# A change to a kernel

A Trainium2 kernel in raw Bass. Each change is traced through the code before it is run; then its result is given, and at the end why.

## The inputs

From the reference program:

~~~python
kernel_name = 'mk_xattn_seq_d4_seqx_r4_e0c585'
~~~

The reference program's inputs, by name, type and shape:

~~~text
x: float32 [8, 256, 256]
ctx_1024: float32 [8, 256, 256]
mask_Bx1x1xS2_if1: int32 [8, 1, 1, 256]
mask_Bx1xSxS2_if1: int32 [8, 1, 256, 256]
L0_xattn_sa_wq: float32 [256, 256]
L0_xattn_sa_bq: float32 [256]
L0_xattn_sa_wk: float32 [256, 256]
L0_xattn_sa_bk: float32 [256]
L0_xattn_sa_wv: float32 [256, 256]
L0_xattn_sa_bv: float32 [256]
L0_xattn_sa_wo: float32 [256, 256]
L0_xattn_sa_bo: float32 [256]
L0_xattn_ca_wq: float32 [256, 256]
L0_xattn_ca_bq: float32 [256]
L0_xattn_ca_wk: float32 [256, 256]
L0_xattn_ca_bk: float32 [256]
L0_xattn_ca_wv: float32 [256, 256]
L0_xattn_ca_bv: float32 [256]
L0_xattn_ca_wo: float32 [256, 256]
L0_xattn_ca_bo: float32 [256]
L0_xattn_ffn_w1: float32 [1024, 256]
L0_xattn_ffn_b1: float32 [1024]
L0_xattn_ffn_w2: float32 [256, 1024]
L0_xattn_ffn_b2: float32 [256]
L0_xattn_ln1_g: float32 [256]
L0_xattn_ln1_b: float32 [256]
L0_xattn_ln2_g: float32 [256]
L0_xattn_ln2_b: float32 [256]
L0_xattn_ln3_g: float32 [256]
L0_xattn_ln3_b: float32 [256]
L1_xattn_e_wq: float32 [256, 256]
L1_xattn_e_wk: float32 [256, 256]
L1_xattn_e_wv: float32 [256, 256]
L1_xattn_e_wm: float32 [256, 256]
L1_xattn_e_w1: float32 [256, 512]
L1_xattn_e_w2: float32 [512, 256]
L1_xattn_e_g1: float32 [256]
L1_xattn_e_b1: float32 [256]
L1_xattn_e_g2: float32 [256]
L1_xattn_e_b2: float32 [256]
L1_xattn_d_wq0: float32 [256, 256]
L1_xattn_d_wk0: float32 [256, 256]
L1_xattn_d_wv0: float32 [256, 256]
L1_xattn_d_wm0: float32 [256, 256]
L1_xattn_d_wq1: float32 [256, 256]
L1_xattn_d_wk1: float32 [256, 256]
L1_xattn_d_wv1: float32 [256, 256]
L1_xattn_d_wm1: float32 [256, 256]
L1_xattn_d_w1: float32 [256, 512]
L1_xattn_d_w2: float32 [512, 256]
L1_xattn_d_g0: float32 [256]
L1_xattn_d_b0: float32 [256]
L1_xattn_d_g1: float32 [256]
L1_xattn_d_b1: float32 [256]
L1_xattn_d_g2: float32 [256]
L1_xattn_d_b2: float32 [256]
L2_xattn_sa_ln_g: float32 [256]
L2_xattn_sa_ln_b: float32 [256]
L2_xattn_sa_in_w: float32 [768, 256]
L2_xattn_sa_in_b: float32 [768]
L2_xattn_sa_out_w: float32 [256, 256]
L2_xattn_sa_out_b: float32 [256]
L2_xattn_ca_q_ln_g: float32 [256]
L2_xattn_ca_q_ln_b: float32 [256]
L2_xattn_ca_kv_ln_g: float32 [256]
L2_xattn_ca_kv_ln_b: float32 [256]
L2_xattn_ca_in_w: float32 [768, 256]
L2_xattn_ca_in_b: float32 [768]
L2_xattn_ca_out_w: float32 [256, 256]
L2_xattn_ca_out_b: float32 [256]
L2_xattn_moe_ln_g: float32 [256]
L2_xattn_moe_ln_b: float32 [256]
L2_xattn_router_w: float32 [8, 256]
L2_xattn_router_b: float32 [8]
L2_xattn_e_fc1_w: float32 [8, 1024, 256]
L2_xattn_e_fc1_b: float32 [8, 1024]
L2_xattn_e_fc2_w: float32 [8, 256, 1024]
L2_xattn_e_fc2_b: float32 [8, 256]
L3_xattn_mmha_wq: float32 [256, 256]
L3_xattn_mmha_wq_b: float32 [256]
L3_xattn_mmha_wk: float32 [256, 256]
L3_xattn_mmha_wk_b: float32 [256]
L3_xattn_mmha_wv: float32 [256, 256]
L3_xattn_mmha_wv_b: float32 [256]
L3_xattn_mmha_wo: float32 [256, 256]
L3_xattn_mmha_wo_b: float32 [256]
L3_xattn_mha_wq: float32 [256, 256]
L3_xattn_mha_wq_b: float32 [256]
L3_xattn_mha_wk: float32 [256, 256]
L3_xattn_mha_wk_b: float32 [256]
L3_xattn_mha_wv: float32 [256, 256]
L3_xattn_mha_wv_b: float32 [256]
L3_xattn_mha_wo: float32 [256, 256]
L3_xattn_mha_wo_b: float32 [256]
L3_xattn_ln1_g: float32 [256]
L3_xattn_ln1_b: float32 [256]
L3_xattn_ln2_g: float32 [256]
L3_xattn_ln2_b: float32 [256]
L3_xattn_ln3_g: float32 [256]
L3_xattn_ln3_b: float32 [256]
L3_xattn_ffn_w1: float32 [256, 1024]
L3_xattn_ffn_b1: float32 [1024]
L3_xattn_ffn_w2: float32 [1024, 256]
L3_xattn_ffn_b2: float32 [256]
~~~

## The kernel

This version passes the check below. Parts that the changes do not touch are left out, as marked.

~~~python
from contextlib import ExitStack
import numpy as np
import concourse.bass as bass
from concourse import mybir
F32 = mybir.dt.float32
F32R = mybir.dt.float32r
BF16 = mybir.dt.bfloat16
I32 = mybir.dt.int32
U32 = mybir.dt.uint32
ALU = mybir.AluOpType
ACT = mybir.ActivationFunctionType
AX = mybir.AxisListType
P = 128
B = 8
S = 256
D = 256
NT = S // P
NF = D // P
H = 16
DH = D // H
NE = 8
FE = 1024
# ... lines 23 to 27 left out
class Signal:
    def __init__(self, nc, ctx, name):
        self.sem = ctx.enter_context(nc.semaphore(name))
        self.base = 0
        self.per = 0
    def begin(self, per):
        self.per = per
    def end(self, n=B):
        self.base += self.per * n
        self.per = 0
    def at(self, b, k):
        return self.sem, b * self.per + (self.base + k)
def for_sequences(eng, body):
    body(0, 0, True, False)
    with eng.Fori(0, (B - 2) // 2) as i:
# ... lines 43 to 48 stand in the diff
          ("L1df", 2 * 2 * NF * D), ("L2s", 4 * NF * D), ("L2c", 4 * NF * D)] + \
         [(f"E{e}", 2 * 4 * NF * D) for e in range(NE)] + \
         [("L3s", 4 * NF * D), ("L3c", 4 * NF * D), ("L3f", 2 * 4 * NF * D)]
GOFF = {}
_o = 0
for _n, _c in GROUPS:
    GOFF[_n] = _o
    _o += _c
WCOLS = _o
GSIZE = dict(GROUPS)
GINDEX = {n: i for i, (n, _) in enumerate(GROUPS)}
ROWS = {"L0s": ["L0_xattn_sa_bv", "L0_xattn_sa_bo", "L0_xattn_ln1_g", "L0_xattn_ln1_b"],
        "L0c": ["L0_xattn_ca_bv", "L0_xattn_ca_bo", "L0_xattn_ln2_g", "L0_xattn_ln2_b"],
# ... lines 62 to 98 left out
class Core:
    def __init__(self, nc, ctx, d):
        self.nc, self.d = nc, d
        sb = lambda n, s, t=F32: ctx.enter_context(nc.sbuf_tensor(n, s, t))
# ... lines 103 to 106 left out
        self.rows = [sb(f"rows{i}", [P, MAXROWS, D]) for i in range(2)]
# ... lines 108 to 118 left out
    def s(self, name):
        if name not in self.sig:
            self.sig[name] = Signal(self.nc, self.ctx, name)
        return self.sig[name]
    def begin(self, **per):
        for n, k in per.items():
            self.s(n).begin(k)
        self.begun = list(per)
        return [self.s(n) for n in per]
# ... lines 128 to 133 left out
def load_group(core, pool, name):
    nc, d = core.nc, core.d
    g = GINDEX[name]
    par = g % 2
# ... lines 138 to 140 left out
    if name in ROWS and name != "E0":
        nr = len(ROWS[name])
        src = d["rows"][ROFF[name]:ROFF[name] + nr, :].partition_broadcast(P)
        pool.dma_start(core.rows[par][:, 0:nr, :], src).then_inc(core.s("rows_in").sem, 16)
# ... lines 145 to 152 left out
    for c in range(n):
# ... lines 154 to 160 left out
        if name in ("L0s", "L0c", "L2s", "L2c", "L3s", "L3c") and c == 0:
            sc = core.s("w_scaled")
            pool.tensor_scalar(st, st, DH ** -0.5, None, ALU.mult).then_inc(sc.sem, 1)
# ... lines 164 to 168 left out
        pool.tensor_tensor(wl[:, a:z], st, wh[:, a:z].bitcast(F32), ALU.subtract).then_inc(split.sem, 1)
# ... lines 170 to 175 left out
    par = GINDEX[name] % 2
# ... lines 177 to 181 left out
def project_features(pe, out, wh, wl, off, width, xh, xl, tiles, n=S):
# ... lines 183 to 202 left out
class Source:
    def __init__(self, core, ctx, tag, kind, ln=None, state=None, dram=None):
        nc = core.nc
        sb = lambda n, s, t=F32: ctx.enter_context(nc.sbuf_tensor(f"{core.phase}_{tag}_{n}", s, t))
        self.core, self.tag, self.ln, self.state, self.dram = core, tag, ln, state, dram
# ... lines 208 to 214 left out
            self.mv = sb("mv", [P, NT, 2])
            self.lnv = sb("lnv", [P, NT])
            self.rstd = sb("rstd", [P, NT])
        per = {f"{tag}_in": NT if ln else 1, f"{tag}_turned": 1, f"{tag}_hi": NF if ln else 1, f"{tag}_lo": 1}
# ... lines 219 to 223 left out
        self.per = per
    def sg(self, n):
        return self.core.s(f"{self.tag}_{n}")
    def load(self, sp, b):
        if self.dram is None:
            return
        if self.ln:
            sp.wait_ge(*self.sg("in").at(b, 0))
            sp.dma_start(self.raw[:, :, :], self.dram[:, bass.ds(NT * b, NT), :]).then_inc(self.sg("load").sem, 16)
        else:
            sp.wait_ge(*self.sg("turned").at(b, 0))
            sp.dma_start(self.x_in[:, :, :], self.dram[:, bass.ds(NT * b, NT), :]).then_inc(self.sg("in").sem, 16)
# ... lines 236 to 239 left out
    def dve_stats(self, v, b):
# ... lines 241 to 250 left out
        v.wait_ge(*self.sg("rstd").at(b, 0))
        v.sem_inc(self.sg("aggr").sem, 1)
        for t in range(NT):
            v.bn_aggr(self.mv[:, t, :], self.stats[:, t, :]).then_inc(self.sg("mv").sem, 1)
    def act_rstd(self, a, b):
        if self.ln is None:
            return
        a.wait_ge(*self.sg("mv").at(b, NT))
        a.activation(self.lnv[:, :], self.mv[:, :, 1], ACT.Ln, bias=self.core.eps[:, 0:1]).then_inc(self.sg("lnv").sem, 1)
        a.wait_ge(*self.sg("lnv").at(b, 1))
        a.wait_ge(*self.sg("in").at(b, 0))
        a.activation(self.rstd[:, :], self.lnv[:, :], ACT.Exp, scale=-0.5).then_inc(self.sg("rstd").sem, 1)
    def dve_norm(self, v, b):
        if self.ln is None:
            return
        v.wait_ge(*self.sg("rstd").at(b, 1))
        v.wait_ge(*self.sg("turned").at(b, 0))
        for t in range(NT):
            v.tensor_scalar(self.x_in[:, t, :], self.src(b, t), self.mv[:, t, 0:1], self.rstd[:, t:t + 1],
                            ALU.subtract, ALU.mult).then_inc(self.sg("in").sem, 1)
    def pe_turn(self, pe, b, out):
        pe.wait_ge(*self.sg("in").at(b, self.sg("in").per))
        turn(pe, self.core, out, self.x_in).then_inc(self.sg("turned").sem, 1)
    def act_hi(self, a, b, src, used):
        a.wait_ge(*self.sg("turned").at(b, 1))
        if self.ln is None:
            a.wait_ge(*used.at(b, 0))
            a.activation(self.xh[:, :, :], src, ACT.Copy).then_inc(self.sg("hi").sem, 1)
            return
        a.wait_ge(*self.sg("lo").at(b, 0))
        for f in range(NF):
            a.activation(self.full[:, f, :], src[:, f, :], ACT.Identity, bias=self.core.col(self.ln[1], f),
                         scale=self.core.col(self.ln[0], f)).then_inc(self.sg("full").sem, 1)
    def dve_lo(self, v, b, src, used):
# ... lines 285 to 293 left out
        v.wait_ge(*self.sg("hi").at(b, 1))
        v.tensor_tensor(self.xl[:, :, :], self.full[:, :, :], self.xh[:, :, :].bitcast(F32), ALU.subtract
                        ).then_inc(self.sg("lo").sem, 1)
class Finish:
    def __init__(self, core, ctx, kind, rows, bias, g, state):
        nc = core.nc
        sb = lambda n, s, t=F32: ctx.enter_context(nc.sbuf_tensor(f"{core.phase}_fin_{n}", s, t))
        self.core, self.kind, self.rows, self.bias, self.g, self.state = core, kind, rows, bias, g, state
        self.y = sb("y", [P, NT, D])
        self.z = sb("z", [P, NT, D]) if kind != "pre" else None
        if kind != "pre":
            self.stats = sb("stats", [P, NT, 6])
# ... lines 306 to 329 stand in the diff
        if self.kind == "post":
            v.tensor_tensor(self.y[:, :, :], self.y[:, :, :], x, ALU.add).then_inc(s("fin_y").sem, 1)
            v.wait_ge(*s("fin_y").at(b, 1))
        for t in range(NT):
            v.bn_stats(self.stats[:, t, :], self.y[:, t, :]).then_inc(s("fin_stats").sem, 1)
        v.wait_ge(*s("fin_stats").at(b, NT))
        v.sem_inc(s("fin_aggr").sem, 1)
        for t in range(NT):
            v.bn_aggr(self.mv[:, t, :], self.stats[:, t, :]).then_inc(s("fin_mv").sem, 1)
    def act_rstd(self, a, b):
        s = self.core.s
        if self.kind == "pre":
            return
        a.wait_ge(*s("fin_mv").at(b, NT))
        a.activation(self.lnv[:, :], self.mv[:, :, 1], ACT.Ln, bias=self.core.eps[:, 0:1]).then_inc(s("fin_lnv").sem, 1)
        a.wait_ge(*s("fin_lnv").at(b, 1))
        a.activation(self.rstd[:, :], self.lnv[:, :], ACT.Exp, scale=-0.5).then_inc(s("fin_rstd").sem, 1)
    def dve_norm(self, v, b):
# ... lines 348 to 367 stand in the diff
        core.phase = name
        sb = lambda n, s, t=F32: ctx.enter_context(nc.sbuf_tensor(f"{name}_{n}", s, t))
        wh, wl, rows = weights_of(core, name)
        w_at = lambda m: m * NF * D
        q = Source(core, ctx, "q", kind, **q_src)
        kv = Source(core, ctx, "kv", kind, **kv_src) if kv_src else q
        cross = kv is not q
        G8 = H // NF
        qh = [sb(f"qh{i}", [P, NF, S], F32R) for i in range(2)]
        ql = [sb(f"ql{i}", [P, NF, S], F32R) for i in range(2)]
        k2 = sb("k2", [P, NF, 2, S], F32R)
        kh, kl = k2[:, :, 0, :], k2[:, :, 1, :]
        kx = sb("kx", [P, NF, 2, G8, S], F32R)
        vx = [sb(f"vx{i}", [P, NT, H // 2, 2, 2 * DH]) for i in range(2)]
        e = sb("e", [P, 2, NT, 2, S])
        et = sb("et", [P, G8, NT, S])
# ... lines 384 to 391 left out
        fin = Finish(core, ctx, kind, rows, 1, g, core.X)
# ... lines 393 to 396 left out
        U = H // 2
# ... lines 398 to 400 left out
        core.begin(**q.per, **(kv.per if cross else {}), **fin.per,
# ... lines 402 to 404 left out
                   out_psum=1, mask_in=16 if mask in ("self", "keys") else 0, mask_b=1)
        s = core.s
        NEG = s("neg").per // U
        M = bank(core, 7)
        O = bank(core, 6)
# ... lines 410 to 416 left out
        with nc.Block() as block:
            @block.sync
            def _(sp):
                def kx_dma(b, ft):
                    for i in range(G8):
                        r = slice(DH * i, DH * (i + 1))
                        sp.dma_start(kx[r, ft, :, i, :].bitcast(F32), k2[r, ft, :, :].bitcast(F32)).then_inc(s(f"kx{ft}").sem, 16)
                def inputs(b):
# ... lines 425 to 427 left out
                    if mask == "self" or mask == "keys":
                        sp.wait_ge(*s("mask_b").at(b, 0))
                        src = (core.d["mask_self"][:, bass.ds(NT * b, NT), :] if mask == "self" else
                               core.d["mask_keys"][bass.ds(b, 1), :].partition_broadcast(P))
                        sp.dma_start(mi[:, :, :], src).then_inc(s("mask_in").sem, 16)
                def body(b, par, first, last):
                    if not last:
                        inputs(b + 1)
                        nb = b + 1
                        sp.wait_ge(*s("kh").at(nb, NF))
                        sp.wait_ge(*s("kl").at(nb, NF))
                        sp.wait_ge(*s("scores").at(b, U // NF))
                        kx_dma(nb, 0)
                        sp.wait_ge(*s("scores").at(b, U))
                        kx_dma(nb, 1)
                inputs(0)
                sp.wait_ge(*s("kh").at(0, NF))
                sp.wait_ge(*s("kl").at(0, NF))
                sp.wait_ge(kx_zero.sem, kx_zero.base + 2)
# ... lines 447 to 450 left out
            def _(pool):
                pool.memset(kx[:, 1, :, :, :].bitcast(F32), 0.0).then_inc(kx_zero.sem, 1)
                pool.memset(vx[0][:, :, :, :, :], 0.0).then_inc(vx_zero.sem, 1)
                pool.memset(vx[1][:, :, :, :, :], 0.0).then_inc(vx_zero.sem, 1)
                if nxt:
                    load_group(core, pool, nxt)
            @block.tensor
            def _(pe):
                def scores(b, par, u):
# ... lines 460 to 471 left out
                    elif not (isinstance(b, int) and b == 0):
                        pe.wait_ge(*s("exps").at(b - 1, NE_ * (U - 1)))
# ... lines 474 to 501 left out
                def pv(b, par, ft):
                    pe.wait_ge(*s("et_v").at(b, ETN * (U // NF) * (ft + 1)))
                    pe.wait_ge(*s("et_a").at(b, ETN * (U // NF) * (ft + 1)))
# ... lines 505 to 524 left out
                def out_proj(b):
                    pe.wait_ge(*s("oh").at(b, 1))
                    pe.wait_ge(*s("ol").at(b, 1))
                    project_tokens(pe, M, wh, wl, w_at(3), oh, ol).then_inc(s("out_psum").sem, 1)
                def split_done(src, b):
                    pe.wait_ge(*src.sg("lo").at(b, 1))
                    pe.wait_ge(*src.sg("hi").at(b, src.sg("hi").per))
# ... lines 532 to 547 left out
                def body(b, par, first, last):
                    for u in range(U):
# ... lines 550 to 576 left out
                        if not last:
                            if u == 3:
                                if not first:
                                    pe.wait_ge(*s("fin_read").at(b - 1, 1))
# ... lines 581 to 601 left out
                pe.wait_ge(*s("fin_read").at(B - 2, 1))
                turn_rcp(B - 1)
                pe.wait_ge(*s("rt").at(B - 1, 1))
                out_proj(B - 1)
            @block.scalar
            def _(a):
                def exps(b, par, u, t):
                    if t == 0:
# ... lines 610 to 614 left out
                        elif not (isinstance(b, int) and b == 0):
                            a.wait_ge(*s("et_psum").at(b - 1, U - 1))
                    n = keys_of[t]
                    for h in range(2):
                        hd = 2 * u + h
                        a.activation(e[:, u % 2, t, h, 0:n], SC[u % 2][:, t, h, 0:n], ACT.Exp,
                                     bias=neg[:, u % 2, t, h:h + 1],
                                     accum_out=den[:, par, t, hd:hd + 1]).then_inc(s("exps").sem, 1)
                def copy_et(b, u):
# ... lines 624 to 629 left out
                    if mask == "causal":
                        a.activation(et[:, i, 0, :], ET[:, 1, 0, :], ACT.Copy).then_inc(s("et_a").sem, 1)
                        a.activation(et[:, i, 1, P:S], ET[:, 1, 1, P:S], ACT.Copy).then_inc(s("et_a").sem, 1)
                    else:
                        a.activation(et[:, i, :, :], ET[:, 1, :, :], ACT.Copy).then_inc(s("et_a").sem, 1)
                def copy_rt(b):
                    a.wait_ge(*s("rt_psum").at(b, 1))
                    a.wait_ge(*s("on").at(b, 0))
                    a.activation(rt[:, :, :], M, ACT.Copy).then_inc(s("rt").sem, 1)
                def hi_q(b, par):
                    a.wait_ge(*s("q_psum").at(b, 1))
                    for f in range(NF):
                        dst = qh[par][:, f, :]
                        a.activation(dst, M[:, f, :], ACT.Identity, bias=bq(f)).then_inc(s("qh").sem, 1)
                def hi_k(b):
# ... lines 645 to 647 left out
                    for f in range(NF):
                        a.activation(kh[:, f, :], M[:, f, :], ACT.Identity, bias=bk(f)).then_inc(s("kh").sem, 1)
                def body(b, par, first, last):
# ... lines 651 to 688 left out
            def _(v):
                def maxes(b, u):
                    v.wait_ge(*s("scores").at(b, u + 1))
                    if mask == "causal":
                        for t in range(NT):
                            v.tensor_reduce(neg[:, u % 2, t, :], SC[u % 2][:, t, :, 0:keys_of[t]], AX.X, ALU.max,
                                            negate=True).then_inc(s("neg").sem, 1)
                    else:
                        v.tensor_reduce(neg[:, u % 2, :, :], SC[u % 2], AX.X, ALU.max,
                                        negate=True).then_inc(s("neg").sem, 1)
                def copy_et(b, u):
# ... lines 700 to 705 left out
                    if mask == "causal":
                        v.tensor_copy(et[:, i, 0, :], ET[:, 0, 0, :]).then_inc(s("et_v").sem, 1)
                        v.tensor_copy(et[:, i, 1, P:S], ET[:, 0, 1, P:S]).then_inc(s("et_v").sem, 1)
                    else:
                        v.tensor_copy(et[:, i, :, :], ET[:, 0, :, :]).then_inc(s("et_v").sem, 1)
                def recips(b, par):
                    v.wait_ge(*s("exps").at(b, NE_ * U))
# ... lines 713 to 719 left out
                def normalise(b):
# ... lines 721 to 723 left out
                    v.tensor_tensor(on[:, :, :], O, rt[:, :, :], ALU.mult).then_inc(s("on").sem, 1)
                    v.wait_ge(*s("on").at(b, 1))
                    v.wait_ge(*s("out_psum").at(b, 0))
                    v.tensor_copy(oh[:, :, :], on[:, :, :]).then_inc(s("oh").sem, 1)
                    v.wait_ge(*s("oh").at(b, 1))
                    v.tensor_tensor(ol[:, :, :], on[:, :, :], oh[:, :, :].bitcast(F32), ALU.subtract).then_inc(s("ol").sem, 1)
                def lo_q(b, par):
                    v.wait_ge(*s("qh").at(b, NF))
                    for f in range(NF):
                        v.scalar_tensor_tensor(ql[par][:, f, :], M[:, f, :], bq(f), qh[par][:, f, :].bitcast(F32),
                                               ALU.add, ALU.subtract).then_inc(s("ql").sem, 1)
                def lo_k(b):
# ... lines 736 to 738 left out
                    for f in range(NF):
                        v.scalar_tensor_tensor(kl[:, f, :], M[:, f, :], bk(f), kh[:, f, :].bitcast(F32),
                                               ALU.add, ALU.subtract).then_inc(s("kl").sem, 1)
                def spread_v(b, par):
                    v.wait_ge(*s("v_psum").at(b, 1))
                    src = M.rearrange("p t (g x d) -> p t g x d", x=2, d=DH)
                    bv = rows[:, 0, :].rearrange("p (g x d) -> p g x d", x=2, d=DH)
                    for x in range(2):
                        v.tensor_tensor(vx[par][:, :, :, x, x * DH:(x + 1) * DH], src[:, :, :, x, :],
                                        bv[:, :, x, :].unsqueeze(1).broadcast_to([P, NT, H // 2, DH]), ALU.add
                                        ).then_inc(s("vx").sem, 1)
                def convert_mask(b, par):
                    if mask in ("self", "keys"):
                        v.wait_ge(*s("mask_in").at(b, 16))
                        v.tensor_scalar(mb[par][:, :, :], mi[:, :, :], 0.0, MASKED, ALU.is_equal, ALU.mult
                                        ).then_inc(s("mask_b").sem, 1)
                def body(b, par, first, last):
                    for u in range(U):
                        if u == 0 and not first:
                            recips(b - 1, 1 - par)
                        if u == 3 and not first:
# ... lines 760 to 769 stand in the diff
                            if u == 4:
                                lo_k(b + 1)
                            if u == 5 and cross:
# ... lines 773 to 778 stand in the diff
                            copy_et(b - 1, U - 1)
                        if not last:
                            if u == 0:
                                kv.dve_stats(v, b + 1)
                                kv.dve_norm(v, b + 1)
                            if u == 2 and cross:
                                q.dve_stats(v, b + 1)
                            if u == 3 and cross:
                                q.dve_norm(v, b + 1)
                            if u == 3:
                                convert_mask(b + 1, 1 - par)
                        if not first:
                            if u == 1:
                                normalise(b - 1)
                            if u == 4:
                                fin.dve_norm(v, b - 1)
# ... lines 795 to 813 left out
                recips(B - 1, 1)
                copy_et(B - 1, U - 1)
                normalise(B - 1)
                fin.dve_read(v, B - 1, M, s("out_psum"), 1)
                fin.dve_norm(v, B - 1)
        kx_zero.base += 2
        vx_zero.base += 2
        core.end()
def hidden_bank(core, j):
    return core.psum[:, j, :].rearrange("p (a n) -> p a n", a=2)
def feed_forward(core, name, src, hidden, b1, kind, bias, g, state, nxt):
    nc = core.nc
    with ExitStack() as ctx:
        core.phase = name
        sb = lambda n, s, t=F32: ctx.enter_context(nc.sbuf_tensor(f"{name}_{n}", s, t))
        wh, wl, rows = weights_of(core, name)
        q = Source(core, ctx, "q", kind, **src)
# ... lines 831 to 848 stand in the diff
                    load_group(core, pool, nxt)
            @block.tensor
            def _(pe):
                def turn_q(b):
                    pe.wait_ge(*q.sg("lo").at(b, 0))
                    q.pe_turn(pe, b, M)
                def hidden_of(b):
# ... lines 856 to 882 stand in the diff
                            for f in (2 * j, 2 * j + 1):
# ... lines 884 to 931 stand in the diff
LB = P + P // LD
def linear_attention(core, name, q_src, kv_src, g, state, nxt):
    nc = core.nc
    with ExitStack() as ctx:
        core.phase = name
        sb = lambda n, s, t=F32: ctx.enter_context(nc.sbuf_tensor(f"{name}_{n}", s, t))
        wh, wl, rows = weights_of(core, name)
        w_at = lambda m: m * NF * D
        q = Source(core, ctx, "q", "inner", **q_src)
        kv = Source(core, ctx, "kv", "inner", **kv_src) if kv_src else q
        cross = kv is not q
        fin = Finish(core, ctx, "inner", rows, None, g, state)
        ex = sb("ex", [P, NF, S])
        rl = sb("rl", [P, NF, S])
        exk = sb("exk", [P, NT, D])
        rlk = sb("rlk", [P, NT, D])
        qe = [sb(f"qe{i}", [P, NF, S]) for i in range(2)]
# ... lines 949 to 960 left out
        M, QB, KB, VB, TM = (bank(core, i) for i in (7, 0, 1, 2, 6))
# ... lines 962 to 965 left out
        with nc.Block() as block:
            @block.sync
            def _(sp):
                sp.nop()
            @block.gpsimd
            def _(pool):
                if nxt:
                    load_group(core, pool, nxt)
            @block.tensor
            def _(pe):
# ... lines 976 to 978 left out
                def turn_q(b):
                    if not (isinstance(b, int) and b == 0):
                        free(kv, b - 1)
                    q.pe_turn(pe, b, M)
# ... lines 983 to 1014 left out
                def turn_message(b):
                    pe.wait_ge(*s("ms").at(b, NT))
                    pe.wait_ge(*s("fin_read").at(b, 0))
                    turn(pe, core, TM, ms).then_inc(s("mt_psum").sem, 1)
                def out_proj(b):
                    pe.wait_ge(*s("ml").at(b, 1))
                    project_tokens(pe, TM, wh, wl, w_at(3), mh, ml).then_inc(s("out_psum").sem, 1)
                def body(b, par, first, last):
# ... lines 1023 to 1045 left out
            def _(a):
                def used(src):
                    return s("v_psum") if src is kv else s("q_psum")
                def phi_parts(b, src, psum, ex_, rl_, n):
# ... lines 1050 to 1052 left out
                    a.activation(rl_[:, :, :], psum, ACT.Relu).then_inc(s(f"{n}_rl").sem, 1)
                def front(b):
                    q.act_hi(a, b, M, used(q))
                    if cross:
                        kv.act_hi(a, b, M, used(kv))
                    phi_parts(b, q, QB, ex, rl, "q")
                def message_hi(b):
                    a.wait_ge(*s("mt_psum").at(b, 1))
                    a.wait_ge(*s("out_psum").at(b, 0))
                    a.activation(mh[:, :, :], TM, ACT.Copy).then_inc(s("mh").sem, 1)
                def body(b, par, first, last):
                    if not last:
                        front(b + 1)
# ... lines 1066 to 1071 stand in the diff
                phi_parts(0, kv, KB, exk, rlk, "k")
                for_sequences(a, body)
            @block.vector
            def _(v):
                def used(src):
                    return s("v_psum") if src is kv else s("q_psum")
                def phi(b, out, ex_, rl_, n):
                    v.wait_ge(*s(f"{n}_rl").at(b, 1))
                    v.wait_ge(*s(f"{n}_ex").at(b, 1))
                    v.scalar_tensor_tensor(out[:, :, :], ex_[:, :, :], 1.0, rl_[:, :, :], ALU.min, ALU.add
                                           ).then_inc(s(f"{n}e").sem, 1)
                def phi_k(b):
                    v.wait_ge(*s("kv_psum").at(b, 0))
# ... lines 1085 to 1094 left out
                def message(b):
                    v.wait_ge(*s("msg_psum").at(b, 1))
                    v.wait_ge(*s("zr").at(b, 0))
                    v.tensor_scalar(z[:, :, :, :], MS[:, :, :, P:LB], 1e-6, None, ALU.add).then_inc(s("z").sem, 1)
# ... lines 1099 to 1108 left out
                def message_lo(b):
                    v.wait_ge(*s("mh").at(b, 1))
                    v.tensor_tensor(ml[:, :, :], TM, mh[:, :, :].bitcast(F32), ALU.subtract).then_inc(s("ml").sem, 1)
                def body(b, par, first, last):
# ... lines 1113 to 1146 left out
def load_expert(core, pool, e, par):
# ... lines 1148 to 1155 left out
    pool.dma_start(core.rows[par][:, 0:1, :],
                   d["rows"][bass.ds(ROFF["E0"] + e, 1), :].partition_broadcast(P)).then_inc(s("xw_row").sem, 16)
    for c in range(STAGES - 1):
        bring(c)
    for c in range(n):
# ... lines 1161 to 1168 left out
        pool.tensor_tensor(wl[:, a:z], st, wh[:, a:z].bitcast(F32), ALU.subtract).then_inc(s("xw_split").sem, 1)
    pool.wait_ge(*s("xw_row").at(e, 16))
def gates(core, ctx, nxt_unused=None):
    nc = core.nc
    sb = lambda n, s, t=F32: ctx.enter_context(nc.sbuf_tensor(f"moe_{n}", s, t))
# ... lines 1174 to 1176 left out
    with ExitStack() as inner:
        sb = lambda n, s, t=F32: inner.enter_context(nc.sbuf_tensor(f"moe_{n}", s, t))
# ... lines 1179 to 1195 left out
        M, L = bank(core, 7), bank(core, 6)
        one = s("gate_step")
        base = one.base
        with nc.Block() as block:
            @block.gpsimd
            def _(pool):
                load_expert(core, pool, 0, 0)
            @block.tensor
            def _(pe):
                def body(b, par, first, last):
                    if not first:
                        pe.wait_ge(*q.sg("lo").at(b, 0))
                    q.pe_turn(pe, b, M)
                    pe.wait_ge(*q.sg("lo").at(b, 1))
                    pe.wait_ge(*s("lg").at(b, 0))
                    for t in range(NT):
                        for k in range(NF):
                            m = three_pass(pe, L[:, t, 0:NE], q.xh[:, k, t * P:(t + 1) * P],
                                           q.xl[:, k, t * P:(t + 1) * P], rh[:, k, :], rl[:, k, :],
                                           k == 0, k == NF - 1)
                    m.then_inc(s("lg_psum").sem, 1)
# ... lines 1217 to 1219 left out
            def _(a):
                def body(b, par, first, last):
                    q.act_rstd(a, b)
                    q.act_hi(a, b, M, None)
                    cols = bass.ds(b * S, S)
                    a.wait_ge(*q.sg("hi").at(b, 1))
                    a.wait_ge(*q.sg("lo").at(b, 1))
                    a.sem_inc(s("split_seen").sem, 1)
                    a.activation(xah[:, :, cols], q.xh[:, :, :].bitcast(F32), ACT.Copy).then_inc(s("xa_h").sem, 1)
                    a.activation(xal[:, :, cols], q.xl[:, :, :].bitcast(F32), ACT.Copy).then_inc(s("xa_l").sem, 1)
# ... lines 1230 to 1234 left out
            def _(v):
                def body(b, par, first, last):
                    q.dve_stats(v, b)
                    q.dve_norm(v, b)
                    v.wait_ge(*s("xa_h").at(b, 0))
                    v.wait_ge(*s("xa_l").at(b, 0))
                    q.dve_lo(v, b, M, s("lg_psum"))
                    v.wait_ge(*s("lg_psum").at(b, 1))
                    v.tensor_tensor(lg[:, bass.ds(NT * b, NT), :], L[:, :, 0:NE],
                                    core.router_b[:, :].unsqueeze(1).broadcast_to([P, NT, NE]), ALU.add
                                    ).then_inc(s("lg").sem, 1)
# ... lines 1246 to 1253 left out
                v.wait_ge(*s("lg").at(B - 1, 1))
# ... lines 1255 to 1276 left out
def experts(core, nxt):
    nc = core.nc
    s = core.s
    core.phase = "moe"
    with ExitStack() as ctx:
# ... lines 1282 to 1286 left out
        sb = lambda n, s, t=F32: ctx.enter_context(nc.sbuf_tensor(f"moe_{n}", s, t))
        HT = FE // P
        NB = HT // 2
        act = sb("gelu", [P, HT, S])
        hh = [sb(f"hid_hi{i}", [P, HT, S], F32R) for i in range(2)]
        hl = [sb(f"hid_lo{i}", [P, HT, S], F32R) for i in range(2)]
        y = sb("y", [P, NT, D])
        b1e = sb("b1e", [P, HT])
        core.begin(hid_psum=NB, gelu=HT, hid_hi=NB, hid_lo=NB, out_psum=1, y=1, mixed=NT)
        O = bank(core, 6)
        with nc.Block() as block:
            @block.gpsimd
            def _(pool):
                def body(e, par, first, last):
                    if last:
                        pool.wait_ge(*s("mixed").at(B * (NE - 1), 0))
                        pool.wait_ge(*s("xw_split").at(NE - 1, GSIZE["E0"] // CHUNK))
                        load_group(core, pool, nxt)
                    else:
                        if not first:
                            pool.wait_ge(*s("mixed").at(B * e, 0))
                        load_expert(core, pool, e + 1, 1 - par)
                for_sequences(pool, body)
            @block.tensor
            def _(pe):
                def expert(e, ep, first_e, last_e):
                    wh, wl = core.wh[ep], core.wl[ep]
                    def hidden_of(b):
                        n = B * e + b
                        pe.wait_ge(*s("gelu").at(n, 0))
                        for j in range(NB):
                            cols = bass.ds(b * S, S)
                            o = hidden_bank(core, j)
                            for i, f in enumerate((2 * j, 2 * j + 1)):
                                for k in range(NF):
                                    a = k * FE + f * P
                                    m = three_pass(pe, o[:, i, :], wh[:, a:a + P], wl[:, a:a + P],
                                                   xah[:, k, cols], xal[:, k, cols], k == 0, k == NF - 1)
                            m.then_inc(s("hid_psum").sem, 1)
                    def body(b, par, first, last):
                        if not last:
                            hidden_of(b + 1)
                        n = B * e + b
                        pe.wait_ge(*s("hid_lo").at(n, NB))
                        pe.wait_ge(*s("y").at(n, 0))
                        project_tokens(pe, O, wh, wl, NF * FE, hh[par], hl[par], HT).then_inc(s("out_psum").sem, 1)
# ... lines 1333 to 1337 left out
            def _(a):
                def expert(e, ep, first_e, last_e):
                    a.wait_ge(*s("gelu").at(B * e, 0))
# ... lines 1341 to 1344 left out
                    def body(b, par, first, last):
                        n = B * e + b
                        a.wait_ge(*s("hid_lo").at(n, 0))
                        for j in range(NB):
                            a.wait_ge(*s("hid_psum").at(n, j + 1))
                            for f in (2 * j, 2 * j + 1):
                                a.activation(act[:, f, :], hidden_bank(core, j)[:, f % 2, :], ACT.Gelu,
                                             bias=b1e[:, f:f + 1]
                                             ).then_inc(s("gelu").sem, 1)
# ... lines 1354 to 1357 left out
            def _(v):
                def expert(e, ep, first_e, last_e):
                    def splits(b, par):
                        n = B * e + b
                        for j in range(NB):
                            t = slice(2 * j, 2 * j + 2)
                            v.wait_ge(*s("gelu").at(n, 2 * (j + 1)))
                            v.tensor_copy(hh[par][:, t, :], act[:, t, :]).then_inc(s("hid_hi").sem, 1)
                            v.wait_ge(*s("hid_hi").at(n, j + 1))
                            v.tensor_tensor(hl[par][:, t, :], act[:, t, :], hh[par][:, t, :].bitcast(F32),
                                            ALU.subtract).then_inc(s("hid_lo").sem, 1)
                    def body(b, par, first, last):
# ... lines 1370 to 1390 left out
def program(nc, d):
    with ExitStack() as ctx:
        core = Core(nc, ctx, d)
        s = core.s
        sb = lambda n, sh, t=F32: ctx.enter_context(nc.sbuf_tensor(n, sh, t))
        core.eps = sb("eps", [P, 1])
        core.blocks = sb("blocks", [P, LB])
        core.router_w = sb("router_w", [P, NF, NE])
        core.router_b = sb("router_b", [P, NE])
        core.iota = sb("iota", [P, NE])
        core.raw_sems = [s(f"w_raw{i}") for i in range(STAGES)]
        with nc.Block() as block:
            @block.sync
            def _(sp):
                for dst, src in ((core.X[:, :, :], d["x"]), (core.cols[:, :], d["cols"]), (core.ident[:, :], d["ident"]),
                                 (core.tri[:, :], d["tri"]), (core.blocks[:, :], d["blocks"]),
                                 (core.router_w[:, :, :], d["router_w"]),
                                 (core.router_b[:, :], d["router_b"].partition_broadcast(P)),
                                 (core.iota[:, :], d["iota"].partition_broadcast(P))):
                    sp.dma_start(dst, src).then_inc(s("first_loads").sem, 16)
                sp.wait_ge(s("first_loads").sem, 8 * 16)
            @block.gpsimd
            def _(pool):
                load_group(core, pool, "L0s")
            @block.vector
            def _(v):
                v.memset(core.eps[:, :], EPS).then_inc(s("set_up").sem, 1)
                v.wait_ge(s("first_loads").sem, 8 * 16)
                v.tensor_copy(core.ident_bf[:, :], core.ident[:, :]).then_inc(s("set_up").sem, 1)
                v.tensor_copy(core.tri_bf[:, :], core.tri[:, :]).then_inc(s("set_up").sem, 1)
                for i, n in enumerate(BQS):
                    v.tensor_scalar(core.bq4[:, i, :], core.cols[:, COFF[n]:COFF[n] + NF], DH ** -0.5, None, ALU.mult
                                    ).then_inc(s("set_up").sem, 1)
        bq = lambda i: (lambda f: core.bq4[:, i, f:f + 1])
        bk = lambda n: (lambda f: core.col(n, f))
        X = core.X
# ... lines 1427 to 1429 left out
        with ExitStack() as l1:
            C = l1.enter_context(nc.sbuf_tensor("C", [P, B * NT, D], F32))
            with nc.Block() as block:
                @block.sync
                def _(sp):
                    sp.dma_start(C[:, :, :], d["ctx"]).then_inc(s("ctx_in").sem, 16)
                @block.vector
                def _(v):
                    v.wait_ge(s("ctx_in").sem, 16)
                    v.tensor_tensor(C[:, :, :], C[:, :, :], C[:, :, :], ALU.add).then_inc(s("set_up").sem, 1)
# ... lines 1440 to 1456 left out
        with nc.Block() as block:
            @block.sync
            def _(sp):
                sp.dma_start(d["out"], X[:, :, :]).then_inc(s("stored").sem, 16)
                sp.wait_ge(s("stored").sem, 16)
# ... lines 1462 to 1521 left out
~~~

## The check

Each version is built for the chip and then run in the instruction-level simulator with its race detector on. The run must end, and the outputs must be finite and agree with the reference within bounds. A version can fail by a data race, a semaphore race, a deadlock, NaN or inf, wrong values, a read of memory that it has not written, or a refusal by the build. The simulator fills memory that was never written with NaN and refuses most reads of bytes that still belong to an earlier tile. The race detector takes semaphore waits and drains, with what follows from them, as order. Queue order serves between TensorE's matmuls and transposes, except in the row-tile case below; on another engine it does not order a compute instruction's write after an earlier compute instruction's read, whatever the distance. It also counts as data races, when nothing orders them, two engines on one PSUM bank and 32-partition quadrant, reads included; two matmuls from different row tiles of one tiling mode into one bank and quadrant; and two Pool instructions in which different Q7 cores both read or both write the same 16 partitions, the cores being counted from each operand's start partition. A wait on an engine's compute instruction covers its earlier compute instructions. Most reads of SBUF or PSUM bytes last written under another tensor's name are refused, padding included.

## Change 1, to the kernel above

~~~diff
--- before.py
+++ after.py
@@ -43,6 +43,13 @@
         body(2 * i + 1, 1, False, False)
         body(2 * i + 2, 0, False, False)
     body(B - 1, 1, False, True)
+def for_sequences_ahead(eng, body):
+    body(0, 0, True, 2)
+    with eng.Fori(0, (B - 4) // 2) as i:
+        body(2 * i + 1, 1, False, 2)
+        body(2 * i + 2, 0, False, 2)
+    for b in range(B - 3, B):
+        body(b, b % 2, False, min(2, B - 1 - b))
 ATT = ("att", 4 * NF * D)
 GROUPS = [("L0s", 4 * NF * D), ("L0c", 4 * NF * D), ("L0f", 2 * 4 * NF * D),
           ("L1e", 4 * NF * D), ("L1ef", 2 * 2 * NF * D), ("L1s", 4 * NF * D), ("L1c", 4 * NF * D),
@@ -306,24 +313,30 @@
             self.mv = sb("mv", [P, NT, 2])
             self.lnv = sb("lnv", [P, NT])
             self.rstd = sb("rstd", [P, NT])
-        self.per = {"fin_read": 1, "fin_done": 1}
-        if kind == "inner":
-            self.per["fin_norm2"] = 1
+        self.per = {"fin_read": 1, "fin_done": NT if kind == "post" else 1}
         if kind != "pre":
-            self.per.update({"fin_y": 1, "fin_stats": NT, "fin_aggr": 1, "fin_mv": NT, "fin_lnv": 1, "fin_rstd": 1,
-                             "fin_norm": NT, "fin_scaled": 1})
+            self.per["fin_y" if kind == "post" else "fin_scaled"] = 1 if kind == "post" else NT
+            self.per.update({"fin_stats": NT, "fin_aggr": 1, "fin_mv": NT, "fin_lnv": 1, "fin_rstd": 1,
+                             "fin_norm": NT})
     def row(self, r):
         return self.rows[:, r:r + 1, :].broadcast_to([P, NT, D])
+    def act_read(self, a, b, out, out_sig, out_n):
+        s = self.core.s
+        if self.kind != "inner":
+            return
+        a.wait_ge(*out_sig.at(b, out_n))
+        a.wait_ge(*s("fin_norm").at(b, 0))
+        a.activation(self.y[:, :, :], out, ACT.Copy).then_inc(s("fin_read").sem, 1)
     def dve_read(self, v, b, out, out_sig, out_n):
         s = self.core.s
-        v.wait_ge(*out_sig.at(b, out_n))
-        v.wait_ge(*s("fin_done").at(b, 0))
         x = self.state[:, bass.ds(NT * b, NT), :]
-        if self.bias is not None:
+        if self.kind == "inner":
+            v.wait_ge(*s("fin_read").at(b, 1))
+        else:
+            v.wait_ge(*out_sig.at(b, out_n))
+            v.wait_ge(*s("fin_done").at(b, 0))
             v.tensor_tensor(self.y[:, :, :], out, self.row(self.bias), ALU.add).then_inc(s("fin_read").sem, 1)
-        else:
-            v.tensor_copy(self.y[:, :, :], out).then_inc(s("fin_read").sem, 1)
-        v.wait_ge(*s("fin_read").at(b, 1))
+            v.wait_ge(*s("fin_read").at(b, 1))
         if self.kind == "pre":
             v.tensor_tensor(x, x, self.y[:, :, :], ALU.add).then_inc(s("fin_done").sem, 1)
             return
@@ -348,20 +361,21 @@
         s = self.core.s
         if self.kind == "pre":
             return
-        x = self.state[:, bass.ds(NT * b, NT), :]
+        v.wait_ge(*s("fin_mv").at(b, NT))
+        for t in range(NT):
+            v.scalar_tensor_tensor(self.z[:, t, :], self.y[:, t, :], self.mv[:, t, 0:1], self.rows[:, self.g, :],
+                                   ALU.subtract, ALU.mult).then_inc(s("fin_norm").sem, 1)
         v.wait_ge(*s("fin_rstd").at(b, 1))
+        v.wait_ge(*s("fin_norm").at(b, NT))
         for t in range(NT):
-            v.tensor_scalar(self.z[:, t, :], self.y[:, t, :], self.mv[:, t, 0:1], self.rstd[:, t:t + 1],
-                            ALU.subtract, ALU.mult).then_inc(s("fin_norm").sem, 1)
-        v.wait_ge(*s("fin_norm").at(b, NT))
-        v.tensor_tensor(self.z[:, :, :], self.z[:, :, :], self.row(self.g), ALU.mult).then_inc(s("fin_scaled").sem, 1)
-        v.wait_ge(*s("fin_scaled").at(b, 1))
+            out = self.state[:, NT * b + t, :] if self.kind == "post" else self.z[:, t, :]
+            v.scalar_tensor_tensor(out, self.z[:, t, :], self.rstd[:, t:t + 1], self.rows[:, self.g + 1, :],
+                                   ALU.mult, ALU.add
+                                   ).then_inc(s("fin_done" if self.kind == "post" else "fin_scaled").sem, 1)
         if self.kind == "inner":
-            v.tensor_tensor(self.z[:, :, :], self.z[:, :, :], self.row(self.g + 1), ALU.add).then_inc(s("fin_norm2").sem, 1)
-            v.wait_ge(*s("fin_norm2").at(b, 1))
+            x = self.state[:, bass.ds(NT * b, NT), :]
+            v.wait_ge(*s("fin_scaled").at(b, NT))
             v.tensor_tensor(x, x, self.z[:, :, :], ALU.add).then_inc(s("fin_done").sem, 1)
-        else:
-            v.tensor_tensor(x, self.z[:, :, :], self.row(self.g + 1), ALU.add).then_inc(s("fin_done").sem, 1)
 def attention(core, name, q_src, kv_src, bq, bk, kind, g, mask, nxt):
     nc = core.nc
     with ExitStack() as ctx:
@@ -760,10 +774,6 @@
                             fin.dve_read(v, b - 1, M, s("out_psum"), 1)
                         if u == 7 and not last:
                             spread_v(b + 1, 1 - par)
-                        if u < U - 1:
-                            maxes(b, u + 1)
-                        elif not last:
-                            maxes(b + 1, 0)
                         if not last:
                             if u == 2:
                                 kv.dve_lo(v, b + 1, M, kv_used)
@@ -773,6 +783,10 @@
                                 q.dve_lo(v, b + 1, M, s("q_psum"))
                             if u == 6:
                                 lo_q(b + 1, 1 - par)
+                        if u < U - 1:
+                            maxes(b, u + 1)
+                        elif not last:
+                            maxes(b + 1, 0)
                         if u > 0:
                             copy_et(b, u - 1)
                         elif not first:
@@ -831,18 +845,14 @@
         fin = Finish(core, ctx, kind, rows, bias, g, state)
         HT = hidden // P
         NB = HT // 2
-        relu = sb("relu", [P, HT, S])
+        relu = sb("relu", [P, HT, S]) if b1 else None
         hh = [sb(f"hid_hi{i}", [P, HT, S], F32R) for i in range(2)]
         hl = [sb(f"hid_lo{i}", [P, HT, S], F32R) for i in range(2)]
-        core.begin(**q.per, **fin.per, hid_psum=NB, relu=HT if b1 else NB, hid_hi=NB, hid_lo=NB, out_psum=1)
+        core.begin(**q.per, **fin.per, hid_psum=NB, relu=HT if b1 else 0, hid_hi=NB, hid_lo=NB, out_psum=1)
         s = core.s
         M, O = bank(core, 7), bank(core, 6)
         ready_at, rows_at = core.s("w_split").base, core.s("rows_in").base
-        RN = s("relu").per // NB
         with nc.Block() as block:
-            @block.sync
-            def _(sp):
-                sp.nop()
             @block.gpsimd
             def _(pool):
                 if nxt:
@@ -856,27 +866,35 @@
                     pe.wait_ge(*q.sg("lo").at(b, 1))
                     pe.wait_ge(*q.sg("hi").at(b, q.sg("hi").per))
                     for j in range(NB):
-                        pe.wait_ge(*s("relu").at(b, 0))
+                        if b1:
+                            pe.wait_ge(*s("relu").at(b, 0))
+                        else:
+                            pe.wait_ge(*s("hid_lo").at(b, 0))
                         project_features(pe, hidden_bank(core, j), wh, wl, 0, hidden, q.xh, q.xl,
                                          (2 * j, 2 * j + 1)).then_inc(s("hid_psum").sem, 1)
                 def out_of(b, par):
+                    pe.wait_ge(*s("hid_hi").at(b, NB))
                     pe.wait_ge(*s("hid_lo").at(b, NB))
                     pe.wait_ge(*s("fin_read").at(b, 0))
                     project_tokens(pe, O, wh, wl, NF * hidden, hh[par], hl[par], HT).then_inc(s("out_psum").sem, 1)
-                def body(b, par, first, last):
-                    if not last:
-                        turn_q(b + 1)
+                def body(b, par, first, ahead):
+                    if ahead:
+                        hidden_of(b + 1)
+                    if ahead == 2:
+                        turn_q(b + 2)
                     out_of(b, par)
-                    if not last:
-                        hidden_of(b + 1)
                 pe.wait_ge(s("w_split").sem, ready_at)
-                turn_q(0)
+                q.pe_turn(pe, 0, M)
                 hidden_of(0)
-                for_sequences(pe, body)
+                turn_q(1)
+                for_sequences_ahead(pe, body)
             @block.scalar
             def _(a):
-                def relus(b):
-                    a.wait_ge(*s("hid_lo").at(b, 0))
+                def relus(b, par):
+                    if b1:
+                        a.wait_ge(*s("hid_lo").at(b, 0))
+                    elif not (isinstance(b, int) and b < 2):
+                        a.wait_ge(*s("out_psum").at(b - 1, 0))
                     for j in range(NB):
                         a.wait_ge(*s("hid_psum").at(b, j + 1))
                         if b1:
@@ -884,48 +902,72 @@
                                 a.activation(relu[:, f, :], hidden_bank(core, j)[:, f % 2, :], ACT.Relu,
                                              bias=core.col(b1, f)).then_inc(s("relu").sem, 1)
                         else:
-                            a.activation(relu[:, 2 * j:2 * j + 2, :], hidden_bank(core, j), ACT.Relu
-                                         ).then_inc(s("relu").sem, 1)
-                def body(b, par, first, last):
-                    if not last:
-                        q.act_rstd(a, b + 1)
-                        q.act_hi(a, b + 1, M, s("hid_psum"))
-                    fin.act_rstd(a, b)
-                    if not last:
-                        relus(b + 1)
+                            a.activation(hh[par][:, 2 * j:2 * j + 2, :], hidden_bank(core, j), ACT.Relu
+                                         ).then_inc(s("hid_hi").sem, 1)
+                def body(b, par, first, ahead):
+                    if ahead == 2:
+                        q.act_rstd(a, b + 2)
+                    if not first:
+                        fin.act_read(a, b - 1, O, s("out_psum"), 1)
+                        fin.act_rstd(a, b - 1)
+                    if ahead:
+                        relus(b + 1, 1 - par)
+                    if ahead == 2:
+                        q.act_hi(a, b + 2, M, s("hid_psum"))
                 a.preload_act_table_set(EXP_LN)
                 q.act_rstd(a, 0)
                 q.act_hi(a, 0, M, s("hid_psum"))
-                relus(0)
-                for_sequences(a, body)
+                q.act_rstd(a, 1)
+                relus(0, 0)
+                q.act_hi(a, 1, M, s("hid_psum"))
+                for_sequences_ahead(a, body)
+                fin.act_read(a, B - 1, O, s("out_psum"), 1)
+                fin.act_rstd(a, B - 1)
             @block.vector
             def _(v):
-                def splits(b, par):
-                    if not (isinstance(b, int) and b < 2):
+                def splits(b, par, tiles):
+                    if b1 and not (isinstance(b, int) and b < 2):
                         v.wait_ge(*s("out_psum").at(b - 1, 0))
-                    for j in range(NB):
+                    for j in tiles:
                         t = slice(2 * j, 2 * j + 2)
-                        v.wait_ge(*s("relu").at(b, RN * (j + 1)))
-                        v.tensor_copy(hh[par][:, t, :], relu[:, t, :]).then_inc(s("hid_hi").sem, 1)
-                        v.wait_ge(*s("hid_hi").at(b, j + 1))
-                        v.tensor_tensor(hl[par][:, t, :], relu[:, t, :], hh[par][:, t, :].bitcast(F32), ALU.subtract
-                                        ).then_inc(s("hid_lo").sem, 1)
-                def body(b, par, first, last):
-                    if not last:
-                        q.dve_stats(v, b + 1)
-                        q.dve_norm(v, b + 1)
-                        q.dve_lo(v, b + 1, M, s("hid_psum"))
-                    fin.dve_read(v, b, O, s("out_psum"), 1)
-                    fin.dve_norm(v, b)
-                    if not last:
-                        splits(b + 1, 1 - par)
+                        if b1:
+                            v.wait_ge(*s("relu").at(b, 2 * (j + 1)))
+                            v.tensor_copy(hh[par][:, t, :], relu[:, t, :]).then_inc(s("hid_hi").sem, 1)
+                            v.wait_ge(*s("hid_hi").at(b, j + 1))
+                            v.tensor_tensor(hl[par][:, t, :], relu[:, t, :], hh[par][:, t, :].bitcast(F32),
+                                            ALU.subtract).then_inc(s("hid_lo").sem, 1)
+                        else:
+                            v.wait_ge(*s("hid_hi").at(b, j + 1))
+                            v.scalar_tensor_tensor(hl[par][:, t, :], hidden_bank(core, j), 0.0,
+                                                   hh[par][:, t, :].bitcast(F32), ALU.max, ALU.subtract
+                                                   ).then_inc(s("hid_lo").sem, 1)
+                def body(b, par, first, ahead):
+                    if ahead == 2:
+                        q.dve_stats(v, b + 2)
+                    if not first:
+                        fin.dve_read(v, b - 1, O, s("out_psum"), 1)
+                    if ahead:
+                        splits(b + 1, 1 - par, range(NB // 2))
+                    if ahead == 2:
+                        q.dve_norm(v, b + 2)
+                    if ahead:
+                        splits(b + 1, 1 - par, range(NB // 2, NB))
+                    if not first:
+                        fin.dve_norm(v, b - 1)
+                    if ahead == 2:
+                        q.dve_lo(v, b + 2, M, s("hid_psum"))
                 q.dve_stats(v, 0)
                 q.dve_norm(v, 0)
                 q.dve_lo(v, 0, M, s("hid_psum"))
+                q.dve_stats(v, 1)
+                q.dve_norm(v, 1)
                 if rows_at:
                     v.wait_ge(s("rows_in").sem, rows_at)
-                splits(0, 0)
-                for_sequences(v, body)
+                splits(0, 0, range(NB))
+                q.dve_lo(v, 1, M, s("hid_psum"))
+                for_sequences_ahead(v, body)
+                fin.dve_read(v, B - 1, O, s("out_psum"), 1)
+                fin.dve_norm(v, B - 1)
         core.end()
 LH = 8
 LD = D // LH
@@ -1066,6 +1108,7 @@
                     message_hi(b)
                     if not last:
                         phi_parts(b + 1, kv, KB, exk, rlk, "k")
+                    fin.act_read(a, b, TM, s("out_psum"), 1)
                     fin.act_rstd(a, b)
                 a.preload_act_table_set(EXP_LN)
                 front(0)
~~~

### Trace

1. Hunks in order.
   - `for_sequences_ahead`: body 0, `Fori(0, 2)`, then bodies 5, 6, 7; the fourth argument becomes `ahead`.
   - `Finish.__init__`, `act_read`, `dve_read`: `fin_done` is NT for post, `fin_norm2` goes, `fin_scaled` is NT for inner. For inner, ScalarE writes `y` from PSUM.
   - `Finish.dve_norm`: two `scalar_tensor_tensor` passes over `y`, `z`, `mv`, `rstd`, `rows`, `state`.
   - attention vector body: `maxes` moves behind the `lo` calls.
   - feed_forward setup: `relu` exists only with `b1`, `relu` per 0 otherwise, sync block removed.
   - feed_forward tensor: hidden banks 0..NB-1, M = 7, O = 6, turns two sequences ahead.
   - feed_forward scalar: Relu straight into `hh[par]` without `b1`; `act_read` added.
   - feed_forward vector: splits in two halves, finish one sequence late.
   - linear_attention scalar: `act_read` from TM, bank 6.

2. Loop cover. B = 8, so `(B - 4) // 2` = 2: i = 0 gives b = 1, 2, i = 1 gives 3, 4, then 5, 6, 7 with ahead 2, 1, 0. Turns: 0 and 1 in the prologue, then 2..7 in bodies 0..5. Hidden: 0 in the prologue, 1..7 in bodies 0..6. Finish: b-1 in bodies 1..7 and 7 after. Parities: body b has par b % 2, and b+1 uses `1 - par`. Every count comes to 8 per signal.

3. Finish signals. Post increments `fin_y` 1, `fin_norm` 2, `fin_done` 2; its per is the same. Inner increments `fin_scaled` 2, `fin_done` 1, `fin_read` 1 (by ScalarE). Pre keeps 1 and 1. Blocks separate a ScalarE `fin_read` from a VectorE one. Any use of `fin_done` in left-out lines is not visible.

4. Inner no longer waits on `fin_done` before the next sequence. Can the first pass write `z` for b while `v.tensor_tensor(x, x, self.z...)` of b-1 still reads it? Between them stands `bn_stats(b)` followed by `v.wait_ge(*s("fin_stats").at(b, NT))`. That waits on a later VectorE instruction, which covers the earlier add. Closed.

5. Can ScalarE overwrite `y` early? `a.wait_ge(*s("fin_norm").at(b, 0))` requires both first-pass reads of `y` for b-1, and those follow `bn_stats(b-1)`. VectorE reads `y` after `fin_read` at (b, 1). Closed both ways.

6. `mv` and `rstd`. The first pass reads `mv` after `fin_mv` reaches NT, a wait newly added. `bn_aggr(b)` rewrites `mv` after `fin_norm` NT of b-1, and the Ln read of b-1 precedes the awaited `fin_rstd`. Exp(b) rewrites `rstd` after `fin_mv(b)`; by then VectorE has waited `fin_done` of b-1 (post) or `fin_scaled` NT (inner), so the readers are done. For `lnv`, Ln(b) follows the same chain from the finished Exp(b-1).

7. Arithmetic: `((y - mean) * g) * rstd + beta` equals the old form. Between passes stands the `fin_norm` NT wait. In-place `z` has the same index on both sides. Post writes `self.state[:, NT * b + t, :]`, shape [P, D], matching `z[:, t, :]` and `rows[:, g + 1, :]`. The printed passing code slices with `bass.ds`; an expression as a plain index is a residual doubt that no printed line settles. The old read of that state slot, `y + x`, was awaited through `fin_y`.

8. Attention. Does any `lo` now wait for work that needs the moved `maxes(b, u + 1)`? At u, ScalarE exps of u use `neg` from the previous trip. `lo_q(b+1)` at u = 6 precedes `maxes(b+1, 0)` at u = 7, which needs the ql-based scores: right order. The ScalarE and tensor bodies are left out, so their place per u cannot be checked; no printed line makes a cycle. `maxes` waits only on `scores`, which PE issues behind `exps`, so `neg` keeps its order. Attention always passes bias 1, which fits pre or post; its unchanged ScalarE body needs `act_read` only for inner. The caller's kind is left out.

9. Feed forward, bank 7. `turn_q(b)` waits `lo.at(b, 0)`; `lo` of b-1 follows `hi`, or ScalarE's `full` read. In the prologue turn 1 follows hidden 0 and `lo(0)`. Then `xh`/`xl` for b+2: `act_hi` or `dve_lo` is given `hid_psum` and waits at (b+2, 0), so hidden(b+1) is finished. The ln part of `dve_lo` is left out.

10. Hidden banks, no `b1`. PE writes bank j, ScalarE reads it at `hid_psum` j+1, then VectorE reads after `v.wait_ge(*s("hid_hi").at(b, j + 1))`. ScalarE is then on bank j+1. PE returns after `hid_lo.at(b, 0)`, which means all VectorE reads of b-1. With `b1` only ScalarE reads the banks, and PE waits `relu.at(b, 0)`. No bank is shared in time. The VectorE operation has one PSUM and one SBUF input, which the Trainium skill's PSUM page permits.

11. `hh`/`hl` reuse. For b = 2, par 0, ScalarE waits `out_psum.at(1, 0)` = base + 1, so out(0) is complete. VectorE's `hl[0]` write has no own wait, but `hid_hi(2, j+1)` comes after ScalarE passed that one. For the last, b = 7 waits base + 6, out(5) done, the right parity. The old VectorE read of `hh` is covered since out waits `hid_lo` NB. The `b1` path keeps its own wait in both halves.

12. Deadlock, body 0: hidden(1) needs lo(1), supplied by the prologue. turn(2) needs norm(2), which follows the first half of splits(1), which needs relus(1) and hidden(1). Then out(0) needs the second half; nothing on VectorE or ScalarE in body 0 needs out(0). Body 1: VectorE read(0) needs out(0), issued in PE body 0. ScalarE order is rstd(3), read(0), fin rstd(0), relus(2), hi(3); rstd(3) needs stats(3), first on VectorE. turn(3) needs norm(3), behind half of splits(2). Final: body 7 only issues out(7), then read(7) and norm(7). No cycle.

13. Source statistics: bn_aggr(b+2) rewrites `mv` after `rstd.at(b+2, 0)`. Norm(b+1), its VectorE reader, has awaited VectorE work behind it in the hi/lo chain of the previous body, the subtraction following `hi`. In the prologue norm(1) precedes lo(1) with the same chain. ScalarE's Exp waits `in.at(b, 0)`. Closed as far as printed.

14. O, bank 6: out(b) waits `fin_read.at(b, 0)`, so ScalarE's (or VectorE's) read of b-1 is complete.

15. Linear attention: TM is read by ScalarE after `out_psum(b, 1)`, and `turn_message(b+1)` waits `fin_read`. `message_lo` reads TM before `ml`, on which out_proj waits. ScalarE already needed `fin_mv(b)`, hence out_psum(b), at this spot, so no new cycle on that side. `fin_norm(b, 0)` is work VectorE did before reading b.

16. Space shrinks, since `relu` vanishes without `b1`. ScalarE output into F32R already occurs in `act_hi`. Relu is in every table set by the Trainium skill's ScalarE page.

17. Weighing. No fault is certain. The riskiest new accesses are `hl[par]` without a direct release, closed by the `hid_hi` wait behind ScalarE's `out_psum` wait, and inner `z`, closed by the `fin_stats` wait. Doubts left are the dynamic state index and the unseen attention bodies. The forecast is a pass.

Verdict before the run: it passes the check (chance of passing: 77 in 100).

### Result

The version passed the check.

## Why change 1 passed

A near version failed with a data race:

~~~text
RaceCondition: Single-core race (core 0)
READ(L0s_fin_mv) without proper synchronization with prior op WRITE(L0s_fin_mv) which is DVE instruction #325, but this READ is only synchronized with DVE instructions through #324.
Prior Instruction I-2388 : DVE BNStatsAggregate out=[dt.float32@L0s_fin_mv_set:[[4, 128], [1, 2]]] in=[dt.float32@L0s_fin_stats_set:[[12, 128], [1, 6]]]  update:S[fin_mv]++1
[cut]
~~~

From that version to this one:

~~~diff
--- before.py
+++ after.py
@@ -316,6 +316,7 @@
         self.per = {"fin_read": 1, "fin_done": NT if kind == "post" else 1}
         if kind != "pre":
-            self.per.update({"fin_y": 1, "fin_stats": NT, "fin_aggr": 1, "fin_mv": NT, "fin_lnv": 1, "fin_rstd": 1,
-                             "fin_norm": NT, "fin_scaled": NT})
+            self.per["fin_y" if kind == "post" else "fin_scaled"] = 1 if kind == "post" else NT
+            self.per.update({"fin_stats": NT, "fin_aggr": 1, "fin_mv": NT, "fin_lnv": 1, "fin_rstd": 1,
+                             "fin_norm": NT})
     def row(self, r):
         return self.rows[:, r:r + 1, :].broadcast_to([P, NT, D])
@@ -361,4 +362,5 @@
         if self.kind == "pre":
             return
+        v.wait_ge(*s("fin_mv").at(b, NT))
         for t in range(NT):
             v.scalar_tensor_tensor(self.z[:, t, :], self.y[:, t, :], self.mv[:, t, 0:1], self.rows[:, self.g, :],
@@ -847,5 +849,5 @@
         hh = [sb(f"hid_hi{i}", [P, HT, S], F32R) for i in range(2)]
         hl = [sb(f"hid_lo{i}", [P, HT, S], F32R) for i in range(2)]
-        core.begin(**q.per, **fin.per, hid_psum=NB, relu=HT, hid_hi=NB, hid_lo=NB, out_psum=1)
+        core.begin(**q.per, **fin.per, hid_psum=NB, relu=HT if b1 else 0, hid_hi=NB, hid_lo=NB, out_psum=1)
         s = core.s
         M, O = bank(core, 7), bank(core, 6)
~~~

The easiest break was in the rewritten `Finish.dve_norm`. Before the change, its first read of `mv` stood behind `v.wait_ge(*s("fin_rstd").at(b, 1))`. ScalarE's `fin_rstd` itself follows `a.wait_ge(*s("fin_mv").at(b, NT))`, so that wait also covered both `bn_aggr` writes.

The new first pass reads `self.mv[:, t, 0:1]` and needs no `rstd`, so the `fin_rstd` wait moved behind it. The added `v.wait_ge(*s("fin_mv").at(b, NT))` replaces the lost order.

The near version lacks that line. Its message names the write `DVE BNStatsAggregate` on `L0s_fin_mv`, instruction #325, with the read synchronized only through #324. The reader is not named; it is likely a first-pass `scalar_tensor_tensor`.

The deciding rule comes from the message and the check: a read after a write needs a wait or a drain, even on VectorE. The Trainium skill's VectorE page agrees that the DRAIN gives no same-engine read-after-write safety. It also measures that one intervening op removes the stale read. In `dve_norm` at least one VectorE op lies between each `bn_aggr` and its reader, so harm on a chip from the near version is unclear.

The second pass has its own waits, `fin_rstd` at 1 and `fin_norm` at NT.

The trace in hindsight. The forecast was right. Step 6 decided it: it names the `fin_mv` wait as newly added before the `mv` read. Step 17 then ranks `hl[par]` and inner `z` as riskiest, while the near run failed on `mv`.

Step 12 is false in "body 7 only issues out(7), then read(7) and norm(7)". That holds for the tensor engine alone; in body 7 ScalarE runs `act_read` for 6, and VectorE runs `dve_read` and `dve_norm` for 6. Its "Then out(0) needs the second half" is false too: `out_of` for 0 waits on `hid_hi` and `hid_lo` of sequence 0, which the prologue supplies, and the second half in body 0 belongs to `splits` for 1. The absence of a cycle stands.

The pass settles the open doubts on the plain index `NT * b + t` and on the order of attention's left-out bodies, in the simulator only. Steps 8, 9, 13 and 15 rested partly on left-out lines.

To carry over. When a VectorE pass is moved ahead of a wait on another engine's result, list every operand that wait had covered indirectly, here `mv` through `fin_rstd`, and check that each is still covered by a wait or an explicit drain.
